# A change to a kernel

A Trainium2 kernel in raw Bass. Each change is traced through the code before it is run; then its result is given, and at the end why.

## The inputs

From the reference program:

~~~python
kernel_name = 'mk_macaron_d1_jaxref_r4_12f82f'
_drawn_inputs = setup_inputs
def setup_inputs(seed: int=0):
    np.random.seed(seed)
    _w = jnp.asarray
    def _L0_attn_setup():
        import jax, jax.numpy as jnp
        import numpy as np
        import math
        B, T, E, H = (4, 512, 256, 16)
        D = E // H
        rng = jax.random.key(seed)
        k1, k2, k3, k4, k5 = jax.random.split(rng, 5)
        scale_w = 1.0 / math.sqrt(E)
        return {'query': jax.random.normal(k1, (B, T, E), jnp.float32), 'key': jax.random.normal(k2, (B, T, E), jnp.float32), 'value': jax.random.normal(k3, (B, T, E), jnp.float32), 'in_proj_weight': jax.random.normal(k4, (3 * E, E), jnp.float32) * scale_w, 'out_proj_weight': jax.random.normal(k5, (E, E), jnp.float32) * scale_w}
    _L0_attn_in = _L0_attn_setup()
    def _L0_ffn_setup():
        import jax, jax.numpy as jnp
        import numpy as np
        E = 8
        K = 2
        D = 256
        B, N = (4, 1024)
        DC = 128
        key = jax.random.key(seed)
        ks = jax.random.split(key, 6)
        x = jax.random.normal(ks[0], (B, N, D), jnp.float32)
        cond = jax.random.normal(ks[1], (B, N, DC), jnp.float32)
        mask = jnp.ones((B, N), jnp.float32)
        W_shared = jax.random.normal(ks[2], (D, D), jnp.float32) * 0.02
        W_expert = jax.random.normal(ks[3], (D, D), jnp.float32) * 0.02
        W_gate = jax.random.normal(ks[4], (D, E - 1), jnp.float32) * 0.02
        bias = jnp.zeros((D,), jnp.float32)
        return dict(x=x, cond=cond, mask=mask, W_shared=W_shared, W_expert=W_expert, W_gate=W_gate, bias=bias)
    _L0_ffn_in = _L0_ffn_setup()
    _d = {'L0_attn_query': _L0_attn_in['query'], 'L0_attn_key': _L0_attn_in['key'], 'L0_attn_value': _L0_attn_in['value'], 'L0_attn_in_proj_weight': _L0_attn_in['in_proj_weight'], 'L0_attn_out_proj_weight': _L0_attn_in['out_proj_weight'], 'L0_ffn_cond': _L0_ffn_in['cond'], 'L0_ffn_mask': _L0_ffn_in['mask'], 'L0_ffn_W_shared': _L0_ffn_in['W_shared'], 'L0_ffn_W_expert': _L0_ffn_in['W_expert'], 'L0_ffn_W_gate': _L0_ffn_in['W_gate'], 'L0_ffn_bias': _L0_ffn_in['bias']}
    _x0 = _d['L0_attn_query']
    _d['L0_attn_query'] = jax.random.normal(jax.random.fold_in(jax.random.key(seed), 1), (8, 1024, 256), dtype=_x0.dtype)
    del _x0
    return _d
def setup_inputs(seed=0):
    import zlib
    import numpy as np
    out = dict(_drawn_inputs(seed))
    spreads = {'L0_ffn_bias': (0.0, 0.1)}
    factors = {}
    for name, (base, spread) in spreads.items():
        noise = np.random.default_rng([zlib.crc32(name.encode()), seed]).standard_normal(out[name].shape)
        drawn = base * np.exp(spread * noise) if base else spread * noise
        out[name] = jnp.asarray(drawn.astype(out[name].dtype))
    for name, factor in factors.items():
        out[name] = (out[name] * factor).astype(out[name].dtype)
    return out
~~~

## The kernel

This version passes the check below. Parts that the changes do not touch are left out, as marked.

~~~python
from contextlib import ExitStack
import concourse.bass as bass
from concourse import mybir
F32 = mybir.dt.float32
F32R = mybir.dt.float32r
BF16 = mybir.dt.bfloat16
ALU = mybir.AluOpType
ACT = mybir.ActivationFunctionType
AX = mybir.AxisListType
P = 128
B, T, E = 8, 1024, 256
H, D = 16, 16
NEXP = 7
EPS = 1e-5
CHUNK = 512
TPC = CHUNK // P
NCHUNK = B * T // CHUNK
KC = E // P
GH = 4
NG = B * H // GH
GPB = H // GH
KT = T // P
BANK = 512
YL = E + NEXP + 1
W_QK, W_V, W_SH, W_EX, W_OUT = 0, 2 * E, 3 * E, 4 * E, 4 * E + YL
WCOLS = W_OUT + E
W_FFN, W_QKV, W_PROJ = slice(W_SH, W_OUT), slice(W_QK, W_SH), slice(W_OUT, WCOLS)
SROWS = 4 * D
SROWS_M = SROWS + 2
NBUF = 3
AHEAD = 3
MASKED = -1.0e38
SLOTS = [
# ... lines 34 to 43 left out
NSLOT = len(SLOTS)
TILES = NSLOT * GH
DIAG = [[off for j, q0, n, off in s if q0 == j * P] for s in SLOTS]
DIAG_SLOTS = [s for s in range(NSLOT) if DIAG[s]]
LOW_DONE, HIGH_DONE = 4, 8
MAX_SLOTS = [
# ... lines 50 to 59 left out
EARLY = (B - 1) * H
SB = 3
M_BANK = 1
class Arena:
    def __init__(self, nc, ctx, hold=None):
        self.nc, self.ctx, self.hold = nc, ctx, hold
    def sb(self, name, shape, dt=F32):
        return self.ctx.enter_context(self.nc.sbuf_tensor(name, shape, dt))
    def sem(self, name):
        return self.ctx.enter_context(self.nc.semaphore(name))
class Chain:
    def __init__(self, eng, sem, base):
        self.eng, self.sem, self.base, self.n = eng, sem, base, 0
    def __call__(self, ins):
# ... lines 74 to 76 left out
class Hold:
    COLS = 8
    def __init__(self, ar):
        self.dve_out = ar.sb("hold_dve", [P, self.COLS])
        self.pool_out = ar.sb("hold_pool", [P, self.COLS])
# ... lines 82 to 90 left out
GATE_LINKS = 10
class Ffn:
    def __init__(self, ar, name, w, banks, zero, col=0):
        self.w, self.banks, self.hold = w, banks, ar.hold
        sb, sem = (lambda n, s, d=F32: ar.sb(f"{name}_{n}", s, d)), (lambda n: ar.sem(f"{name}_{n}"))
# ... lines 96 to 107 left out
        self.pool_chain = sem("pool_chain")
# ... lines 109 to 114 left out
    def dve_aggregate(self, dve, k, first=False):
# ... lines 116 to 121 left out
    def pool_rstd(self, pool, k, mhalf, first=False):
        ch = Chain(pool, self.pool_chain, k * 4)
        pool.wait_ge(self.mv_ready, k * TPC + TPC)
        if not first:
            pool.wait_ge(self.xn_ready, k * TPC)
        pool.tensor_tensor(self.nmean[:], self.zero[:], self.mv[:, :, 0], ALU.subtract).then_inc(self.pool_chain, 1)
        ch.n += 1
        ch(pool.tensor_scalar(self.veps[:], self.mv[:, :, 1], EPS, None, ALU.add))
        ch(pool.tensor_tensor(self.rstd[:], self.veps[:], mhalf[:], ALU.pow))
        pool.tensor_tensor(self.nbias[:], self.nmean[:], self.rstd[:], ALU.mult).then_inc(self.pool_chain, 1)
    def act_normalise(self, act, k, x, first=False, tiles=range(TPC)):
        if tiles[0] == 0:
            act.wait_ge(self.pool_chain, k * 4 + 4)
            if not first:
                act.wait_ge(self.t_ready, k * KC)
# ... lines 137 to 139 left out
    def pe_transpose(self, pe, k, ident, src=None):
        src = self.xn if src is None else src
        for ch in range(KC):
            for t in range(TPC):
                if ch == 0:
                    pe.wait_ge(self.xn_ready, k * TPC + t + 1)
                last = pe.transpose(self.banks["T"][ch][:, t * P:(t + 1) * P],
                                    src[:, t, ch * P:(ch + 1) * P], ident[:])
            last.then_inc(self.t_ready, 1)
    def act_high(self, act, k):
        for ch in range(KC):
            act.wait_ge(self.t_ready, k * KC + ch + 1)
            act.copy(self.xh[:, ch, :], self.banks["T"][ch][:]).then_inc(self.xh_ready, 1)
    def dve_low(self, dve, k):
        for ch in range(KC):
            dve.wait_ge(self.xh_ready, k * KC + ch + 1)
            dve.tensor_tensor(self.xl[:, ch, :], self.banks["T"][ch][:], self.xh[:, ch, :].bitcast(F32),
                              ALU.subtract).then_inc(self.xl_ready, 1)
# ... lines 158 to 162 left out
class Experts:
    def __init__(self, ar, name, w, banks, ln):
        self.w, self.banks, self.ln = w, banks, ln
        sb, sem = (lambda n, s, d=F32: ar.sb(f"{name}_{n}", s, d)), (lambda n: ar.sem(f"{name}_{n}"))
# ... lines 167 to 174 left out
        self.rden = sb("rden", [P, TPC])
# ... lines 176 to 184 left out
    def pe_tile(self, pe, k, t):
# ... lines 186 to 192 left out
        lh, ll = self.ln.tile(t)
# ... lines 194 to 199 left out
    def act_tile(self, act, k, t, first=False):
# ... lines 201 to 210 left out
        ch = Chain(dve, self.gate_chain, k * GATE_LINKS)
# ... lines 212 to 216 left out
        ch = Chain(dve, self.gate_chain, k * GATE_LINKS)
        ch.n = 2
# ... lines 219 to 239 left out
    def pool_xb(self, pool, k, x, hbias, first=False):
        for t in range(TPC):
            if not first:
                pool.wait_ge(self.acc_ready, k * TPC - TPC + t + 1)
            pool.tensor_tensor(self.xb[:, t, :], x[:, t, :], hbias[:], ALU.add).then_inc(self.xb_ready, 1)
class _First(int):
    pass
FIRST = _First(0)
class Ahead:
    GROUPS = 2
    STACK = 16 * 8
    def __init__(self, ar):
        self.qs = [ar.sb(f"qs{n}", [P, GH, T], F32R) for n in range(self.GROUPS)]
        self.ks = [ar.sb(f"ks{n}", [P, GH, T], F32R) for n in range(self.GROUPS)]
        self.mask = ar.sb("mask", [P, BANK])
        self.stacked = [ar.sem(f"stacked{n}") for n in range(NBUF)]
        self.ready = ar.sem("rows_ready")
    def load(self, sp, scratch, i, qs, ks, sem):
        b, gg = i // GPB, i % GPB
        for kind, dst, order in ((0, qs, (0, 0, 1, 1)), (1, ks, (0, 1, 0, 1))):
            for n, part in enumerate(order):
                src = scratch["qk_b"][bass.ds(b, 1), kind, part, bass.ds(gg, 1)]
                sp.dma_start(dst[n * D:(n + 1) * D, :, :].bitcast(F32),
                             src.rearrange("a g h d n -> d (a g h) n")).then_inc(sem, 16)
    @staticmethod
    def rows(chain, pool, qs, ks):
        chain(pool.memset(qs[SROWS:P, :, :].bitcast(F32), 0.0))
        chain(pool.memset(ks[SROWS:P, :, :].bitcast(F32), 0.0))
        chain(pool.memset(ks[SROWS:SROWS_M, :, :].bitcast(F32), 1.0))
    def pool_setup(self, pool):
        chain = Chain(pool, self.ready, 0)
        chain(pool.memset(self.mask[:], 0.0))
        diag = self.mask[:, BANK - P:BANK]
        chain(pool.affine_select(out=diag, in_=diag, compare_op=ALU.is_ge, fill=MASKED, base=0,
                                 pattern=[[-1, P]], channel_multiplier=1))
        for n in range(self.GROUPS):
            self.rows(chain, pool, self.qs[n], self.ks[n])
def stage_a(nc, psum, const, io, scratch, ahead):
    ident, mhalf, zero, hbias, wh, wl, hold = const
    with ExitStack() as ctx:
        ar = Arena(nc, ctx, hold)
        banks = {"T": psum[0:2], "F": [psum[2:4], psum[4:6]], "Q": psum[6:8]}
        x = ar.sb("a_x", [P, TPC, E])
        x1 = ar.sb("a_x1", [P, TPC, E])
        qk = ar.sb("a_qk", [P, 2 * KC, 2, CHUNK], F32R)
        v = ar.sb("a_v", [P, TPC, E])
        stage = ar.sb("a_stage", [P, KC, WCOLS])
        brow = ar.sb("a_brow", [P, E])
        ln1 = Ffn(ar, "a_ln1", (wh, wl), banks, zero)
        ln2 = Ffn(ar, "a_ln2", (wh, wl), banks, zero, 1)
        ffn = Experts(ar, "a_ffn", (wh, wl), banks, ln1)
        wf_loaded = ar.sem("wf_loaded")
        wp_loaded = ar.sem("wp_loaded")
# ... lines 293 to 295 left out
        wl_ready = ar.sem("wl_ready")
# ... lines 297 to 305 left out
        NQK, QKV = 2 * KC, 2 * KC + TPC // 2
        PROJ = [("qk", 0), ("qk", 1), ("v", 0), ("v", 1), ("qk", 2), ("qk", 3)]
        PROJ_EARLY = 3
# ... lines 309 to 311 left out
        def _(sp):
            def load_weights(names, sem):
                for name in names:
                    src, col = io["weights"][name]
                    n = src.shape[1]
                    sp.dma_start(stage[:, :, col:col + n], src.rearrange("(k p) n -> p k n", p=P)).then_inc(sem, 16)
            def load(c):
                sp.dma_start(x[:], io["x"][bass.ds(c, 1)].rearrange("a p t e -> p (a t) e")).then_inc(x_loaded, 16)
            def store_x1(c):
                sp.wait_ge(ffn.out_ready, c * TPC + TPC)
                sp.dma_start(scratch["x1"][bass.ds(c, 1)].rearrange("a p t e -> p (a t) e"), x1[:]).then_inc(x1_stored, 16)
            def store_qkv(c):
                for j in range(NQK):
                    sp.wait_ge(ql_ready, c * NQK + j + 1)
                    dst = scratch["qk"][bass.ds(c // 2, 1), j // KC, :, (j % KC) * P:(j % KC + 1) * P, bass.ds(c % 2, 1)]
                    sp.dma_start(dst.rearrange("a q r f n -> r (a q) (f n)"), qk[:, j, :, :].bitcast(F32)).then_inc(qk_stored, 16)
                sp.wait_ge(qh_ready, c * QKV + QKV)
                sp.dma_start(scratch["v"][bass.ds(c, 1)].rearrange("a t p e -> p (a t) e"), v[:]).then_inc(v_stored, 16)
            def step(c, prev, nxt2):
                if nxt2:
                    sp.wait_ge(ln1.xn_ready, c * TPC + 2 * TPC)
                    sp.wait_ge(ffn.xb_ready, c * TPC + 2 * TPC)
                    load(c + 2)
                store_x1(c)
                if prev:
                    store_qkv(c - 1)
            load(0)
            load_weights(("shared", "expert", "gate"), wf_loaded)
            sp.dma_start(brow[:], io["bias"].rearrange("(a n) -> a n", a=1).to_broadcast([P, E])).then_inc(brow_loaded, 16)
            load_weights(("qkv", "out"), wp_loaded)
            sp.wait_ge(ln1.xn_ready, TPC)
            sp.wait_ge(ffn.xb_ready, TPC)
            load(1)
            step(0, False, True)
            with sp.Fori(1, NCHUNK - 2) as c:
                step(c, True, True)
            step(NCHUNK - 2, True, False)
            step(NCHUNK - 1, True, False)
            sp.wait_ge(qk_stored, T // CHUNK * NQK * 16)
            for g in range(ahead.GROUPS):
                ahead.load(sp, scratch, g, ahead.qs[g], ahead.ks[g], ahead.stacked[g])
            store_qkv(NCHUNK - 1)
            sp.wait_ge(x1_stored, NCHUNK * 16)
            sp.wait_ge(qk_stored, NCHUNK * NQK * 16)
            sp.wait_ge(v_stored, NCHUNK * 16)
        @block.gpsimd
        def _(pool):
            pool.memset(ident[:], 0.0).then_inc(c_ready, 1)
            pool.memset(mhalf[:], -0.5).then_inc(c_ready, 1)
            pool.memset(zero[:], 0.0).then_inc(c_ready, 1)
            pool.memset(ffn.ex[:], 0.0).then_inc(c_ready, 1)
            pool.memset(stage[:, :, W_EX + E + NEXP:W_EX + YL], 0.0).then_inc(pad_ready, 1)
            pool.wait_ge(c_ready, 4)
            pool.affine_select(out=ident[:], in_=ident[:], compare_op=ALU.not_equal, fill=1.0, base=0,
                               pattern=[[-1, P]], channel_multiplier=1).then_inc(c_ready, 1)
            pool.wait_ge(x_loaded, 16)
            pool.wait_ge(b_ready, 1)
            ln1.pool_rstd(pool, 0, mhalf, first=True)
            ffn.pool_xb(pool, 0, x, hbias, first=True)
            def step(c, nxt):
                if nxt:
                    ln1.pool_rstd(pool, c + 1, mhalf)
                    ffn.pool_xb(pool, c + 1, x, hbias)
                ln2.pool_rstd(pool, c, mhalf, first=(c is FIRST))
            step(FIRST, True)
            ahead.pool_setup(pool)
            with pool.Fori(1, NCHUNK - 1) as c:
                step(c, True)
            step(NCHUNK - 1, False)
        @block.scalar
        def _(act):
            act.preload_act_table(ACT.Exp)
            def high_weights(cols):
                act.copy(wh[:, :, cols], stage[:, :, cols]).then_inc(wh_ready, 1)
            act.wait_ge(wf_loaded, 3 * 16)
            act.wait_ge(pad_ready, 1)
            high_weights(W_FFN)
            act.wait_ge(x_loaded, 16)
            ln1.act_normalise(act, 0, x, first=True)
# ... lines 391 to 402 left out
            def step(c, prev, nxt, prev_first=False):
                first = c is FIRST
                def norm2(*tiles):
                    if prev:
                        ln2.act_normalise(act, FIRST if prev_first else c - 1, x1, prev_first, tiles)
                def norm1(*tiles):
                    if nxt:
                        ln1.act_normalise(act, c + 1, x, False, tiles)
                norm2(0)
                ffn.act_tile(act, c, 0, first)
                norm2(1, 2)
                ffn.act_tile(act, c, 1, first)
                norm2(3)
                ffn.act_tile(act, c, 2, first)
                if prev:
                    ln2.act_high(act, c - 1)
                norm1(0)
                ffn.act_tile(act, c, 3, first)
                norm1(1)
                ffn.act_exp(act, c)
                norm1(2, 3)
                if prev:
                    for j in range(PROJ_EARLY):
                        high(c - 1, j, prev_first)
                if nxt:
                    ln1.act_high(act, c + 1)
                if prev:
                    for j in range(PROJ_EARLY, QKV):
                        high(c - 1, j, prev_first)
            step(FIRST, False, True)
            act.wait_ge(wp_loaded, 2 * 16)
            high_weights(W_QKV)
            high_weights(W_PROJ)
            step(1, True, True, True)
            with act.Fori(2, NCHUNK - 1) as c:
                step(c, True, True)
            step(NCHUNK - 1, True, False)
            ln2.act_normalise(act, NCHUNK - 1, x1)
            ln2.act_high(act, NCHUNK - 1)
            for j in range(QKV):
                high(NCHUNK - 1, j, False)
        @block.vector
        def _(dve):
            def low_weights(cols, n):
                dve.wait_ge(wh_ready, n)
                dve.tensor_tensor(wl[:, :, cols], stage[:, :, cols], wh[:, :, cols].bitcast(F32), ALU.subtract).then_inc(wl_ready, 1)
            def low(c, i):
                j = PROJ.index(("qk", i))
# ... lines 451 to 454 left out
            def step(c, prev, nxt):
                ffn.dve_tile(dve, c, 0)
                if nxt:
                    dve.wait_ge(x_loaded, c * 16 + 32)
                    for t in (0, 1):
                        ln1.dve_stats(dve, c + 1, t, x)
                ffn.dve_tile(dve, c, 1)
                if nxt:
                    for t in (2, 3):
                        ln1.dve_stats(dve, c + 1, t, x)
                    ln1.dve_aggregate(dve, c + 1)
                ffn.dve_tile(dve, c, 2)
                if prev:
                    ln2.dve_low(dve, c - 1)
                ffn.dve_tile(dve, c, 3)
                ffn.dve_logits(dve, c)
                ffn.dve_gate(dve, c)
                if prev:
                    low(c - 1, 0)
                    dve.wait_ge(x1_stored, c * 16)
                    dve.wait_ge(ln2.xn_ready, c * TPC)
                for t in range(TPC):
                    ffn.dve_out(dve, c, t, x1)
                    if t:
                        dve.wait_ge(ffn.out_ready, c * TPC + t)
                        ln2.dve_stats(dve, c, t - 1, x1)
                dve.wait_ge(ffn.out_ready, c * TPC + TPC)
                ln2.dve_stats(dve, c, TPC - 1, x1)
                ln2.dve_aggregate(dve, c, first=(c is FIRST))
                if prev:
                    low(c - 1, 1)
                if nxt:
                    ln1.dve_low(dve, c + 1)
                if prev:
                    low(c - 1, 2)
                    low(c - 1, 3)
# ... lines 491 to 493 left out
            ln1.dve_aggregate(dve, 0, first=True)
            low_weights(W_FFN, 1)
            dve.wait_ge(brow_loaded, 16)
            dve.tensor_scalar(hbias[:], brow[:], 0.5, None, ALU.mult).then_inc(b_ready, 1)
            ln1.dve_low(dve, 0)
            step(FIRST, False, True)
            low_weights(W_QKV, 2)
            low_weights(W_PROJ, 3)
            with dve.Fori(1, NCHUNK - 1) as c:
                step(c, True, True)
            step(NCHUNK - 1, True, False)
            ln2.dve_low(dve, NCHUNK - 1)
            for i in range(NQK):
                low(NCHUNK - 1, i)
        @block.tensor
        def _(pe):
            def qkv(c, js, first=False, last=False):
                th, tl = ln2.whole()
                for j in js:
                    kind, i = PROJ[j]
                    if j == 0:
                        pe.wait_ge(ln2.xl_ready, c * KC + KC)
                    if last:
                        pe.wait_ge(ql_ready, c * NQK)
                        pe.wait_ge(qh_ready, c * QKV)
                    elif j in (0, 2):
                        pe.wait_ge(ffn.yl_ready, c * TPC + TPC + 3 + j // 2)
                        pe.wait_ge(ffn.acc_ready, c * TPC + TPC + 3 + j // 2)
                    elif j == 4 and not first:
                        pe.wait_ge(ql_ready, c * NQK)
                    bank = proj_bank[j]
                    if kind == "qk":
                        cols = slice(W_QK + i * P, W_QK + (i + 1) * P)
                        project(pe, bank[:], [wh[:, ch, cols] for ch in range(KC)], [wl[:, ch, cols] for ch in range(KC)],
                                th, tl).then_inc(qkv_ready, 1)
                    else:
                        cols = slice(W_V, W_V + E)
                        for t in (2 * i, 2 * i + 1):
                            lh, ll = ln2.tile(t)
                            done = project(pe, bank[:, (t % 2) * E:(t % 2 + 1) * E], lh, ll,
                                           [wh[:, ch, cols] for ch in range(KC)], [wl[:, ch, cols] for ch in range(KC)])
                        done.then_inc(qkv_ready, 1)
            def step(c, prev, nxt, prev_first=False):
                if prev and not prev_first:
                    pe.wait_ge(ql_ready, c * NQK - 2 * NQK + 2)
                ffn.pe_tile(pe, c, 0)
                if prev and not prev_first:
                    pe.wait_ge(qh_ready, c * QKV - 2 * QKV + 4)
                ffn.pe_tile(pe, c, 1)
                ffn.pe_tile(pe, c, 2)
                if prev:
                    ln2.pe_transpose(pe, c - 1, ident)
                ffn.pe_tile(pe, c, 3)
                if prev:
                    qkv(c - 1, range(PROJ_EARLY), prev_first)
                if nxt:
                    ln1.pe_transpose(pe, c + 1, ident)
                if prev:
                    qkv(c - 1, range(PROJ_EARLY, QKV), prev_first)
            pe.wait_ge(c_ready, 5)
            ln1.pe_transpose(pe, 0, ident)
            pe.wait_ge(wl_ready, 1)
            step(FIRST, False, True)
            pe.wait_ge(wl_ready, 3)
            step(1, True, True, True)
            with pe.Fori(2, NCHUNK - 1) as c:
                step(c, True, True)
            step(NCHUNK - 1, True, False)
            ln2.pe_transpose(pe, NCHUNK - 1, ident)
            qkv(NCHUNK - 1, range(QKV), last=True)
def stage_b(nc, psum, const, scratch, ahead):
    ident, _, zero, *_, hold = const
    with ExitStack() as ctx:
        ar = Arena(nc, ctx, hold)
        s_bank, m_bank, o_bank = psum[0:SB], psum[SB:2 * SB], psum[2 * SB:2 * SB + 2]
        more = range(ahead.GROUPS, NBUF)
        qs = ahead.qs + [ar.sb(f"b_qs{n}", [P, GH, T], F32R) for n in more]
        ks = ahead.ks + [ar.sb(f"b_ks{n}", [P, GH, T], F32R) for n in more]
        mask, stacked, STACK = ahead.mask, ahead.stacked, ahead.STACK
        vx = [ar.sb(f"b_vx{n}", [P, KT, GH, 2 * D]) for n in range(NBUF)]
        vin = ar.sb("b_vin", [P, KT, GH * D])
# ... lines 575 to 583 left out
        rows_ready = ar.sem("b_rows_ready")
# ... lines 585 to 600 left out
        r_stored = ar.sem("b_r_stored")
        ND = len(DIAG_SLOTS)
        class Group:
            def __init__(self, r, k):
                if isinstance(r, int):
                    r, k = 0, NBUF * r + k
# ... lines 607 to 625 left out
        def _(sp):
            def load(g):
                ahead.load(sp, scratch, g.at(1) % NG, qs[g.buf], ks[g.buf], stacked[g.buf])
            def load_v(g):
                i = g.at(1)
                b, gg = i // GPB, i % GPB
                sp.dma_start(vin[:], scratch["v_b"][bass.ds(b, 1), :, :, bass.ds(gg, 1)].rearrange(
                    "a k p g n -> p (a k) (g n)")).then_inc(v_loaded, 16)
            def place_m(g):
                sp.wait_ge(m_out, g.at(1, 1))
                sp.dma_start(qs[g.buf][SROWS:SROWS_M, :, :].rearrange("r h (i p) -> r (h i) p", p=P).bitcast(F32),
                             mt[:].bitcast(F32)).then_inc(m_placed[g.buf], 16)
            def store(g, half):
                sp.wait_ge(o_out, g.at(2, half + 1))
                sp.dma_start(scratch["o"][bass.ds(g.at(1), 1), :, half].rearrange("a r n -> (a r) n"),
                             o[:, half, :]).then_inc(o_stored[half], 16)
            load_v(Group(0, 0))
            place_m(Group(0, 0))
            def step(g, last):
                if not last:
                    if g.first:
                        sp.wait_ge(rows_ready, 3 * len(more))
                    else:
                        sp.wait_ge(s_tile, g.at(TILES))
                    load(g.next(2))
                    sp.wait_ge(vx_ready, g.at(1, 1))
                    load_v(g.next(1))
                if not g.first:
                    store(g.next(-1), 1)
                if not last:
                    place_m(g.next(1))
                else:
                    for half in range(2):
                        sp.wait_ge(o_stored[half], 16 * (NG - GPB))
                    sp.dma_start(den[:], scratch["o_rows"][0:EARLY, D].rearrange("r f n -> r (f n)")).then_inc(den_loaded, 16)
                store(g, 0)
            groups(sp, step)
            sp.wait_ge(r_ready, 1)
            sp.dma_start(scratch["r"][0:EARLY, :], den[:]).then_inc(r_stored, 16)
            store(Group(0, NG - 1), 1)
            for half in range(2):
                sp.wait_ge(o_stored[half], 16 * NG)
            sp.wait_ge(r_stored, 16)
        @block.gpsimd
        def _(pool):
            ones, rows = Chain(pool, ones_ready, 0), Chain(pool, rows_ready, 0)
            for n in range(NBUF):
                ones(pool.memset(vx[n][:], 1.0))
            for n in more:
                ahead.rows(rows, pool, qs[n], ks[n])
            def expand_v(g):
                pool.wait_ge(v_loaded, g.at(16, 16))
                hold.pool(pool, ND, zero)
                pool.tensor_copy(vx[g.buf][:, :, :, 0:D],
                                 vin[:].rearrange("p k (h d) -> p k h d", h=GH)).then_inc(vx_ready, 1)
            def step(g, last):
                for s in DIAG_SLOTS:
                    pool.wait_ge(p_ready, g.at(TILES, GH * (s + 1)))
                    hold.pool(pool, DIAG_SLOTS.index(s), zero)
                    for n, off in enumerate(DIAG[s]):
                        blk = probs[:, s % NBUF, :, off:off + P]
                        ins = pool.affine_select(out=blk, in_=blk, compare_op=ALU.is_ge, fill=0.0, base=0,
                                                 pattern=[[0, GH], [1, P]], channel_multiplier=-1)
                    ins.then_inc(p_masked, 1)
                    if s == LOW_DONE and not last:
                        expand_v(g.next(1))
            expand_v(Group(0, 0))
            groups(pool, step)
        @block.scalar
        def _(act):
            def out_m(g):
                act.wait_ge(m_turned, g.at(1, 1))
                if not g.first:
                    p = g.next(-1)
                    act.wait_ge(m_placed[p.buf], p.turn(16, 16))
                act.copy(mt[:], m_bank[M_BANK][0:2 * GH * KT, 0:P]).then_inc(m_out, 1)
            def out_o(g, half):
                act.wait_ge(pv_done, g.at(NSLOT, (LOW_DONE, HIGH_DONE)[half] + 1))
                if not g.first:
                    act.wait_ge(o_stored[half], g.at(16))
                act.copy(o[:, half, :], o_bank[half][:]).then_inc(o_out, 1)
            def exp(g, s):
                if not (g.first and s < NBUF):
                    act.wait_ge(pv_done, g.at(NSLOT, s - NBUF + 1))
                for h in range(GH):
                    t = s * GH + h
                    act.wait_ge(s_tile, g.at(TILES, t + 1))
                    act.activation(probs[:, s % NBUF, h, :], s_bank[t % SB][:], ACT.Exp).then_inc(p_ready, 1)
            def step(g, last):
                for s in range(NSLOT):
                    exp(g, s)
                    if s == 2 and not g.first:
                        out_o(g.next(-1), 1)
                    if s == NSLOT - AHEAD and not last:
                        out_m(g.next(1))
                    if s == LOW_DONE + 3:
                        out_o(g, 0)
            out_m(Group(0, 0))
            groups(act, step)
            out_o(Group(0, NG - 1), 1)
# ... lines 726 to 768 left out
            def step(g, last):
                if last:
                    dve.wait_ge(den_loaded, 16)
                    dve.reciprocal(den[:], den[:]).then_inc(r_ready, 1)
                    return
                for a in range(AHEAD, NSLOT):
                    for h in range(GH):
                        maximum(g.next(1), a, h)
                next_maxima(g.next(1))
# ... lines 778 to 827 left out
            def step(g, last):
                for s in range(NSLOT):
                    for h in range(GH):
                        score_tile(g, s, h)
                        if not last:
                            a = s + AHEAD
                            if a < NSLOT:
                                max_tile(g.next(1), a, h)
                            else:
                                max_tile(g.next(2), a - NSLOT, h)
                    if s >= 2:
                        values(g, s - 2)
                    elif not g.first:
                        values(g.next(-1), NSLOT - 2 + s)
                    if s == NSLOT - AHEAD and not last:
                        turn_m(g.next(1))
# ... lines 844 to 849 left out
                if a == 0:
                    turn_m(Group(0, 0))
            pe.wait_ge(rows_ready, 3 * len(more))
            groups(pe, step)
            for s in (NSLOT - 2, NSLOT - 1):
                values(Group(0, NG - 1), s)
def stage_c(nc, psum, const, io, scratch):
    ident, mhalf, zero, hbias, wh, wl, hold = const
    with ExitStack() as ctx:
        ar = Arena(nc, ctx, hold)
        banks = {"T": psum[0:2], "F": [psum[2:4], psum[4:6]]}
        o_bank = psum[6:8]
        num = ar.sb("c_num", [P, KC, CHUNK])
        rden = ar.sb("c_rden", [P, KC, CHUNK])
        on = ar.sb("c_on", [P, KC, CHUNK])
        oh = ar.sb("c_oh", [P, KC, CHUNK], F32R)
        ol = ar.sb("c_ol", [P, KC, CHUNK], F32R)
        den = ar.sb("c_den", [P, T * H // P])
        x1 = ar.sb("c_x1", [P, TPC, E])
        x2 = ar.sb("c_x2", [P, TPC, E])
        out = ar.sb("c_out", [P, TPC, E])
        ln = Ffn(ar, "c_ln", (wh, wl), banks, zero)
        ffn = Experts(ar, "c_ffn", (wh, wl), banks, ln)
        den_loaded = ar.sem("c_den_loaded")
        r_ready = ar.sem("c_r_ready")
        r_stored = ar.sem("c_r_stored")
        o_loaded = ar.sem("c_o_loaded")
        x1_loaded = ar.sem("c_x1_loaded")
        on_ready = ar.sem("c_on_ready")
        oh_ready = ar.sem("c_oh_ready")
        ol_ready = ar.sem("c_ol_ready")
        op_ready = ar.sem("c_op_ready")
        x2_ready = ar.sem("c_x2_ready")
        stored = ar.sem("c_stored")
        c_ready = ar.sem("c_c_ready")
        LOADS = 16 * 2 * KC
        block = ctx.enter_context(nc.Block())
        @block.sync
        def _(sp):
            def load_o(c):
                b, half = c // 2, c % 2
                for ch in range(KC):
                    heads = bass.ds(b * H + ch * (H // KC), H // KC)
                    sp.dma_start(num[:, ch, :], scratch["o_rows"][heads, 0:D, bass.ds(half, 1)].rearrange(
                        "h d f n -> h d (f n)")).then_inc(o_loaded, 16)
                    sp.dma_start(rden[:, ch, :], scratch["r"][heads, bass.ds(half * CHUNK, CHUNK)].unsqueeze(1).to_broadcast(
                        [H // KC, D, CHUNK])).then_inc(o_loaded, 16)
            def load_x1(c):
                sp.dma_start(x1[:], scratch["x1"][bass.ds(c, 1)].rearrange("a p t e -> p (a t) e")).then_inc(x1_loaded, 16)
            def store(c):
                sp.wait_ge(ffn.out_ready, c * TPC + TPC)
                sp.dma_start(io["out"][bass.ds(c, 1)].rearrange("a p t e -> p (a t) e"), out[:]).then_inc(stored, 16)
            def step(c, prev2, nxt, nxt2):
                if nxt2:
                    sp.wait_ge(on_ready, c * KC + 2 * KC)
                    load_o(c + 2)
                if nxt:
                    sp.wait_ge(x2_ready, c * TPC + TPC)
                    load_x1(c + 1)
                if prev2:
                    store(c - 2)
            load_o(0)
            load_x1(0)
            sp.dma_start(den[:], scratch["o_rows"][EARLY:B * H, D].rearrange("h f (q n) -> h (f q) n", n=T * H // P)).then_inc(den_loaded, 16)
            sp.wait_ge(on_ready, KC)
            load_o(1)
            step(0, False, True, True)
            sp.wait_ge(r_ready, 1)
            sp.dma_start(scratch["r"][EARLY:B * H, :].rearrange("h (q n) -> (h q) n", n=T * H // P), den[:]).then_inc(r_stored, 16)
            sp.wait_ge(r_stored, 16)
            step(1, False, True, True)
            with sp.Fori(2, NCHUNK - 2) as c:
                step(c, True, True, True)
            step(NCHUNK - 2, True, True, False)
            step(NCHUNK - 1, True, False, False)
            store(NCHUNK - 2)
            store(NCHUNK - 1)
            sp.wait_ge(stored, NCHUNK * 16)
        @block.gpsimd
        def _(pool):
            pool.memset(ffn.ex[:], 0.0).then_inc(c_ready, 1)
            def divide(c, first=False):
                pool.wait_ge(o_loaded, c * LOADS + LOADS)
                if not first:
                    pool.wait_ge(ol_ready, c * KC)
                for ch in range(KC):
                    pool.tensor_tensor(on[:, ch, :], num[:, ch, :], rden[:, ch, :], ALU.mult).then_inc(on_ready, 1)
            def step(c, nxt, first=False):
                if nxt:
                    divide(c + 1)
                ln.pool_rstd(pool, c, mhalf, first)
                ffn.pool_xb(pool, c, x2, hbias, first)
            divide(0, True)
            step(0, True, True)
            with pool.Fori(1, NCHUNK - 1) as c:
                step(c, True)
            step(NCHUNK - 1, False)
        @block.scalar
        def _(act):
            act.wait_ge(c_ready, 1)
            def high(c, first=False):
                if not first:
                    act.wait_ge(op_ready, c * TPC)
                for ch in range(KC):
                    act.wait_ge(on_ready, c * KC + ch + 1)
                    act.copy(oh[:, ch, :], on[:, ch, :]).then_inc(oh_ready, 1)
            def step(c, prev, here, nxt, prev_first=False):
                k = FIRST if prev_first else c - 1
                def normalise(*tiles):
                    if here:
                        ln.act_normalise(act, c, x2, not prev, tiles)
                if prev:
                    ln.act_high(act, k)
                if nxt:
                    high(c + 1)
                if prev:
                    ffn.act_tile(act, k, 0, prev_first)
                    ffn.act_tile(act, k, 1, prev_first)
                normalise(0)
                if prev:
                    ffn.act_tile(act, k, 2, prev_first)
                normalise(1, 2)
                if prev:
                    ffn.act_tile(act, k, 3, prev_first)
                normalise(3)
                if prev:
                    ffn.act_exp(act, k)
            high(0, True)
            step(0, False, True, True)
            step(1, True, True, True, True)
            with act.Fori(2, NCHUNK - 1) as c:
                step(c, True, True, True)
            step(NCHUNK - 1, True, True, False)
            step(NCHUNK, True, False, False)
        @block.vector
        def _(dve):
            def low(c, ch):
                dve.wait_ge(oh_ready, c * KC + ch + 1)
                dve.tensor_tensor(ol[:, ch, :], on[:, ch, :], oh[:, ch, :].bitcast(F32),
                                  ALU.subtract).then_inc(ol_ready, 1)
            def output(c, t):
                if t == 0:
                    if not (isinstance(c, int) and c == 0):
                        dve.wait_ge(stored, c * 16)
                ffn.dve_out(dve, c, t, out)
            def step(c, prev2, prev, here, nxt):
                if here:
                    dve.wait_ge(x1_loaded, c * 16 + 16)
                    if prev:
                        dve.wait_ge(ln.xn_ready, c * TPC)
                        dve.wait_ge(ffn.xb_ready, c * TPC)
                for t in range(TPC):
                    if here:
                        dve.wait_ge(op_ready, c * TPC + t + 1)
                        dve.tensor_tensor(x2[:, t, :], o_bank[t % 2][:, (t // 2) * E:(t // 2 + 1) * E], x1[:, t, :],
                                          ALU.add).then_inc(x2_ready, 1)
                    if prev2 and t == 0:
                        ffn.dve_gate(dve, c - 2)
                    if here:
                        dve.wait_ge(x2_ready, c * TPC + t + 1)
                        ln.dve_stats(dve, c, t, x2)
                    if prev and t == 1:
                        ln.dve_low(dve, c - 1)
                if here:
                    ln.dve_aggregate(dve, c, not prev)
                if prev2:
                    output(c - 2, 0)
                for t in range(TPC):
                    if prev2 and t + 1 < TPC:
                        output(c - 2, t + 1)
                    if prev:
                        if prev2:
                            dve.wait_ge(ffn.out_ready, c * TPC - 2 * TPC + t + 1)
                        ffn.dve_tile(dve, c - 1, t)
                    if nxt and t < KC:
                        low(c + 1, t)
                if prev:
                    ffn.dve_logits(dve, c - 1)
            for ch in range(KC):
                low(0, ch)
            step(0, False, False, True, True)
            dve.wait_ge(den_loaded, 16)
            dve.reciprocal(den[:], den[:]).then_inc(r_ready, 1)
            step(1, False, True, True, True)
            step(2, True, True, True, True)
            with dve.Fori(3, NCHUNK - 1) as c:
                step(c, True, True, True, True)
            step(NCHUNK - 1, True, True, True, False)
            step(NCHUNK, True, True, False, False)
            step(NCHUNK + 1, True, False, False, False)
        @block.tensor
        def _(pe):
            def project_out(c, later, tiles):
                if tiles[0] == 0:
                    pe.wait_ge(ol_ready, c * KC + KC)
                    if later:
                        pe.wait_ge(x2_ready, c * TPC)
                cols = slice(W_OUT, W_OUT + E)
                for t in tiles:
                    if t >= 2:
                        pe.wait_ge(x2_ready, c * TPC + t - 1)
                    toks = slice(t * P, (t + 1) * P)
                    project(pe, o_bank[t % 2][:, (t // 2) * E:(t // 2 + 1) * E],
                            [oh[:, ch, toks] for ch in range(KC)], [ol[:, ch, toks] for ch in range(KC)],
                            [wh[:, ch, cols] for ch in range(KC)],
                            [wl[:, ch, cols] for ch in range(KC)]).then_inc(op_ready, 1)
            def step(c, prev, here=True, prev_first=False):
                k = FIRST if prev_first else c - 1
                if here:
                    project_out(c, prev, [0])
                if prev:
                    ln.pe_transpose(pe, k, ident)
                if here:
                    project_out(c, prev, range(1, TPC))
                if prev:
                    for t in range(TPC):
                        ffn.pe_tile(pe, k, t)
            step(0, False)
            step(1, True, prev_first=True)
            with pe.Fori(2, NCHUNK) as c:
                step(c, True)
            step(NCHUNK, True, here=False)
def macaron(nc, x, wqkv_t, wsh_t, wex_t, wgate, wout_t, bias, out):
    scr_qk = nc.dram_tensor("scr_qk", [B, 2, 2, E, T // CHUNK, CHUNK], F32).ap()
    scr_v = nc.dram_tensor("scr_v", [NCHUNK, TPC, P, E], F32).ap()
    scr_x1 = nc.dram_tensor("scr_x1", [NCHUNK, P, TPC, E], F32).ap()
    scr_o = nc.dram_tensor("scr_o", [NG, P, 2, CHUNK], F32).ap()
    scr_r = nc.dram_tensor("scr_r", [B * H, T], F32).ap()
    scratch = {
        "qk": scr_qk,
        "qk_b": scr_qk.rearrange("b k q (g h d) f n -> b k q g h d (f n)", g=GPB, h=GH),
        "v": scr_v,
        "v_b": scr_v.rearrange("(b f) t p (g n) -> b (f t) p g n", f=2, g=GPB),
        "x1": scr_x1,
# ... lines 1084 to 1087 left out
    io = {
        "x": x.rearrange("(c t p) e -> c p t e", t=TPC, p=P),
        "out": out.rearrange("(c t p) e -> c p t e", t=TPC, p=P),
        "weights": {"qkv": (wqkv_t, W_QK), "shared": (wsh_t, W_SH), "expert": (wex_t, W_EX), "gate": (wgate, W_EX + E),
                    "out": (wout_t, W_OUT)},
        "bias": bias,
    }
    with ExitStack() as ctx:
        ar = Arena(nc, ctx)
        psum = [ctx.enter_context(nc.psum_tensor(f"bank{n}", [P, BANK], F32)) for n in range(8)]
        ident = ar.sb("ident", [P, P])
        mhalf = ar.sb("mhalf", [P, TPC])
        zero = ar.sb("zero", [P, TPC])
        hbias = ar.sb("hbias", [P, E])
        wh = ar.sb("wh", [P, KC, WCOLS], F32R)
        wl = ar.sb("wl", [P, KC, WCOLS], F32R)
        const = (ident, mhalf, zero, hbias, wh, wl, Hold(ar))
        with ExitStack() as both:
            ahead = Ahead(Arena(nc, both))
            stage_a(nc, psum, const, io, scratch, ahead)
            stage_b(nc, psum, const, scratch, ahead)
        stage_c(nc, psum, const, io, scratch)
def kernel(**inputs):
    import numpy as np
    import concourse.bacc as bacc
    from concourse.bass_utils import run_bass_kernel_spmd
    x = np.asarray(inputs["L0_attn_query"])
    arrays = {
# ... lines 1116 to 1125 left out
    args = [nc.dram_tensor(n, a.shape, mybir.dt.from_np(a.dtype), kind="ExternalInput").ap() for n, a in arrays.items()]
    out = nc.dram_tensor("out", [B * T, E], F32, kind="ExternalOutput").ap()
# ... lines 1128 to 1131 left out
~~~

## The check

Each version is built for the chip and then run in the instruction-level simulator with its race detector on. The run must end, and the outputs must be finite and agree with the reference within bounds. A version can fail by a data race, a semaphore race, a deadlock, NaN or inf, wrong values, a read of memory that it has not written, or a refusal by the build. The simulator fills memory that was never written with NaN and refuses most reads of bytes that still belong to an earlier tile.

## Change 1, to the kernel above

~~~diff
--- before.py
+++ after.py
@@ -266,14 +266,34 @@
         chain(pool.memset(qs[SROWS:P, :, :].bitcast(F32), 0.0))
         chain(pool.memset(ks[SROWS:P, :, :].bitcast(F32), 0.0))
         chain(pool.memset(ks[SROWS:SROWS_M, :, :].bitcast(F32), 1.0))
-    def pool_setup(self, pool):
+    def pool_mask(self, pool):
         chain = Chain(pool, self.ready, 0)
         chain(pool.memset(self.mask[:], 0.0))
         diag = self.mask[:, BANK - P:BANK]
         chain(pool.affine_select(out=diag, in_=diag, compare_op=ALU.is_ge, fill=MASKED, base=0,
                                  pattern=[[-1, P]], channel_multiplier=1))
-        for n in range(self.GROUPS):
-            self.rows(chain, pool, self.qs[n], self.ks[n])
+    def pool_rows(self, pool, n):
+        self.rows(Chain(pool, self.ready, 2 + 3 * n), pool, self.qs[n], self.ks[n])
+class First:
+    LOADS = 16 * 2 * KC
+    def __init__(self, ar):
+        self.num = ar.sb("num", [P, KC, CHUNK])
+        self.rden = ar.sb("rden", [P, KC, CHUNK])
+        self.x1 = ar.sb("x1", [P, TPC, E])
+        self.o_loaded = ar.sem("o_loaded")
+        self.x1_loaded = ar.sem("x1_loaded")
+    def load_num(self, sp, scratch, c):
+        for ch in range(KC):
+            heads = bass.ds(c // 2 * H + ch * (H // KC), H // KC)
+            sp.dma_start(self.num[:, ch, :], scratch["o_rows"][heads, 0:D, bass.ds(c % 2, 1)].rearrange(
+                "h d f n -> h d (f n)")).then_inc(self.o_loaded, 16)
+    def load_rden(self, sp, scratch, c):
+        for ch in range(KC):
+            heads = bass.ds(c // 2 * H + ch * (H // KC), H // KC)
+            sp.dma_start(self.rden[:, ch, :], scratch["r"][heads, bass.ds(c % 2 * CHUNK, CHUNK)].unsqueeze(1).to_broadcast(
+                [H // KC, D, CHUNK])).then_inc(self.o_loaded, 16)
+    def load_x1(self, sp, scratch, c):
+        sp.dma_start(self.x1[:], scratch["x1"][bass.ds(c, 1)].rearrange("a p t e -> p (a t) e")).then_inc(self.x1_loaded, 16)
 def stage_a(nc, psum, const, io, scratch, ahead):
     ident, mhalf, zero, hbias, wh, wl, hold = const
     with ExitStack() as ctx:
@@ -343,13 +363,14 @@
             sp.wait_ge(ffn.xb_ready, TPC)
             load(1)
             step(0, False, True)
-            with sp.Fori(1, NCHUNK - 2) as c:
+            with sp.Fori(1, NCHUNK - 1 - ahead.GROUPS) as c:
                 step(c, True, True)
-            step(NCHUNK - 2, True, False)
-            step(NCHUNK - 1, True, False)
             sp.wait_ge(qk_stored, T // CHUNK * NQK * 16)
             for g in range(ahead.GROUPS):
+                c = NCHUNK - 1 - ahead.GROUPS + g
+                step(c, True, c < NCHUNK - 2)
                 ahead.load(sp, scratch, g, ahead.qs[g], ahead.ks[g], ahead.stacked[g])
+            step(NCHUNK - 1, True, False)
             store_qkv(NCHUNK - 1)
             sp.wait_ge(x1_stored, NCHUNK * 16)
             sp.wait_ge(qk_stored, NCHUNK * NQK * 16)
@@ -374,10 +395,16 @@
                     ffn.pool_xb(pool, c + 1, x, hbias)
                 ln2.pool_rstd(pool, c, mhalf, first=(c is FIRST))
             step(FIRST, True)
-            ahead.pool_setup(pool)
-            with pool.Fori(1, NCHUNK - 1) as c:
+            pool.wait_ge(ln2.pool_chain, 4)
+            ahead.pool_mask(pool)
+            step(1, True)
+            pool.wait_ge(ln2.pool_chain, 8)
+            ahead.pool_rows(pool, 0)
+            with pool.Fori(2, NCHUNK - 1) as c:
                 step(c, True)
             step(NCHUNK - 1, False)
+            pool.wait_ge(ln2.pool_chain, 4 * NCHUNK)
+            ahead.pool_rows(pool, 1)
         @block.scalar
         def _(act):
             act.preload_act_table(ACT.Exp)
@@ -417,6 +444,10 @@
                 if prev:
                     ln2.act_high(act, c - 1)
                 norm1(0)
+                if first:
+                    act.wait_ge(wp_loaded, 2 * 16)
+                    high_weights(W_QKV)
+                    high_weights(W_PROJ)
                 ffn.act_tile(act, c, 3, first)
                 norm1(1)
                 ffn.act_exp(act, c)
@@ -430,9 +461,6 @@
                     for j in range(PROJ_EARLY, QKV):
                         high(c - 1, j, prev_first)
             step(FIRST, False, True)
-            act.wait_ge(wp_loaded, 2 * 16)
-            high_weights(W_QKV)
-            high_weights(W_PROJ)
             step(1, True, True, True)
             with act.Fori(2, NCHUNK - 1) as c:
                 step(c, True, True)
@@ -468,6 +496,8 @@
                     ln2.dve_low(dve, c - 1)
                 ffn.dve_tile(dve, c, 3)
                 ffn.dve_logits(dve, c)
+                if c is FIRST:
+                    low_weights(W_QKV, 2)
                 ffn.dve_gate(dve, c)
                 if prev:
                     low(c - 1, 0)
@@ -497,7 +527,6 @@
             dve.tensor_scalar(hbias[:], brow[:], 0.5, None, ALU.mult).then_inc(b_ready, 1)
             ln1.dve_low(dve, 0)
             step(FIRST, False, True)
-            low_weights(W_QKV, 2)
             low_weights(W_PROJ, 3)
             with dve.Fori(1, NCHUNK - 1) as c:
                 step(c, True, True)
@@ -513,6 +542,8 @@
                     kind, i = PROJ[j]
                     if j == 0:
                         pe.wait_ge(ln2.xl_ready, c * KC + KC)
+                        if first:
+                            pe.wait_ge(wl_ready, 3)
                     if last:
                         pe.wait_ge(ql_ready, c * NQK)
                         pe.wait_ge(qh_ready, c * QKV)
@@ -554,14 +585,13 @@
             ln1.pe_transpose(pe, 0, ident)
             pe.wait_ge(wl_ready, 1)
             step(FIRST, False, True)
-            pe.wait_ge(wl_ready, 3)
             step(1, True, True, True)
             with pe.Fori(2, NCHUNK - 1) as c:
                 step(c, True, True)
             step(NCHUNK - 1, True, False)
             ln2.pe_transpose(pe, NCHUNK - 1, ident)
             qkv(NCHUNK - 1, range(QKV), last=True)
-def stage_b(nc, psum, const, scratch, ahead):
+def stage_b(nc, psum, const, scratch, ahead, chunk):
     ident, _, zero, *_, hold = const
     with ExitStack() as ctx:
         ar = Arena(nc, ctx, hold)
@@ -658,14 +688,17 @@
                     for half in range(2):
                         sp.wait_ge(o_stored[half], 16 * (NG - GPB))
                     sp.dma_start(den[:], scratch["o_rows"][0:EARLY, D].rearrange("r f n -> r (f n)")).then_inc(den_loaded, 16)
+                    chunk.load_num(sp, scratch, 0)
+                    chunk.load_x1(sp, scratch, 0)
                 store(g, 0)
             groups(sp, step)
             sp.wait_ge(r_ready, 1)
             sp.dma_start(scratch["r"][0:EARLY, :], den[:]).then_inc(r_stored, 16)
+            sp.wait_ge(r_stored, 16)
+            chunk.load_rden(sp, scratch, 0)
             store(Group(0, NG - 1), 1)
             for half in range(2):
                 sp.wait_ge(o_stored[half], 16 * NG)
-            sp.wait_ge(r_stored, 16)
         @block.gpsimd
         def _(pool):
             ones, rows = Chain(pool, ones_ready, 0), Chain(pool, rows_ready, 0)
@@ -853,19 +886,18 @@
             groups(pe, step)
             for s in (NSLOT - 2, NSLOT - 1):
                 values(Group(0, NG - 1), s)
-def stage_c(nc, psum, const, io, scratch):
+def stage_c(nc, psum, const, io, scratch, chunk):
     ident, mhalf, zero, hbias, wh, wl, hold = const
     with ExitStack() as ctx:
         ar = Arena(nc, ctx, hold)
         banks = {"T": psum[0:2], "F": [psum[2:4], psum[4:6]]}
         o_bank = psum[6:8]
-        num = ar.sb("c_num", [P, KC, CHUNK])
-        rden = ar.sb("c_rden", [P, KC, CHUNK])
+        num, rden, x1, LOADS = chunk.num, chunk.rden, chunk.x1, chunk.LOADS
+        o_loaded, x1_loaded = chunk.o_loaded, chunk.x1_loaded
         on = ar.sb("c_on", [P, KC, CHUNK])
         oh = ar.sb("c_oh", [P, KC, CHUNK], F32R)
         ol = ar.sb("c_ol", [P, KC, CHUNK], F32R)
         den = ar.sb("c_den", [P, T * H // P])
-        x1 = ar.sb("c_x1", [P, TPC, E])
         x2 = ar.sb("c_x2", [P, TPC, E])
         out = ar.sb("c_out", [P, TPC, E])
         ln = Ffn(ar, "c_ln", (wh, wl), banks, zero)
@@ -873,8 +905,6 @@
         den_loaded = ar.sem("c_den_loaded")
         r_ready = ar.sem("c_r_ready")
         r_stored = ar.sem("c_r_stored")
-        o_loaded = ar.sem("c_o_loaded")
-        x1_loaded = ar.sem("c_x1_loaded")
         on_ready = ar.sem("c_on_ready")
         oh_ready = ar.sem("c_oh_ready")
         ol_ready = ar.sem("c_ol_ready")
@@ -882,20 +912,12 @@
         x2_ready = ar.sem("c_x2_ready")
         stored = ar.sem("c_stored")
         c_ready = ar.sem("c_c_ready")
-        LOADS = 16 * 2 * KC
         block = ctx.enter_context(nc.Block())
         @block.sync
         def _(sp):
             def load_o(c):
-                b, half = c // 2, c % 2
-                for ch in range(KC):
-                    heads = bass.ds(b * H + ch * (H // KC), H // KC)
-                    sp.dma_start(num[:, ch, :], scratch["o_rows"][heads, 0:D, bass.ds(half, 1)].rearrange(
-                        "h d f n -> h d (f n)")).then_inc(o_loaded, 16)
-                    sp.dma_start(rden[:, ch, :], scratch["r"][heads, bass.ds(half * CHUNK, CHUNK)].unsqueeze(1).to_broadcast(
-                        [H // KC, D, CHUNK])).then_inc(o_loaded, 16)
-            def load_x1(c):
-                sp.dma_start(x1[:], scratch["x1"][bass.ds(c, 1)].rearrange("a p t e -> p (a t) e")).then_inc(x1_loaded, 16)
+                chunk.load_num(sp, scratch, c)
+                chunk.load_rden(sp, scratch, c)
             def store(c):
                 sp.wait_ge(ffn.out_ready, c * TPC + TPC)
                 sp.dma_start(io["out"][bass.ds(c, 1)].rearrange("a p t e -> p (a t) e"), out[:]).then_inc(stored, 16)
@@ -905,11 +927,9 @@
                     load_o(c + 2)
                 if nxt:
                     sp.wait_ge(x2_ready, c * TPC + TPC)
-                    load_x1(c + 1)
+                    chunk.load_x1(sp, scratch, c + 1)
                 if prev2:
                     store(c - 2)
-            load_o(0)
-            load_x1(0)
             sp.dma_start(den[:], scratch["o_rows"][EARLY:B * H, D].rearrange("h f (q n) -> h (f q) n", n=T * H // P)).then_inc(den_loaded, 16)
             sp.wait_ge(on_ready, KC)
             load_o(1)
@@ -1102,11 +1122,12 @@
         wh = ar.sb("wh", [P, KC, WCOLS], F32R)
         wl = ar.sb("wl", [P, KC, WCOLS], F32R)
         const = (ident, mhalf, zero, hbias, wh, wl, Hold(ar))
+        chunk = First(ar)
         with ExitStack() as both:
             ahead = Ahead(Arena(nc, both))
             stage_a(nc, psum, const, io, scratch, ahead)
-            stage_b(nc, psum, const, scratch, ahead)
-        stage_c(nc, psum, const, io, scratch)
+            stage_b(nc, psum, const, scratch, ahead, chunk)
+        stage_c(nc, psum, const, io, scratch, chunk)
 def kernel(**inputs):
     import numpy as np
     import concourse.bacc as bacc
~~~

### Trace

**Step 1. Hunks in order.**
- `Ahead.pool_setup` splits into `pool_mask` (`ready` 1..2) and `pool_rows(n)` (base `2 + 3 * n`).
- New class `First`: SBUF `num`, `rden`, `x1`; semaphores `o_loaded`, `x1_loaded`; three loaders.
- Stage A sync: the loop ends at `NCHUNK - 1 - GROUPS`; two unrolled steps alternate with `ahead.load`; the last step follows.
- Stage A pool: step 1 is peeled; mask and rows are spread out behind waits on `ln2.pool_chain`.
- Stage A scalar: `high_weights(W_QKV)` and `(W_PROJ)` move into the first step, before `act_tile(3)`.
- Stage A vector: `low_weights(W_QKV, 2)` moves between `dve_logits` and `dve_gate` of the first step.
- Stage A tensor: `wl_ready >= 3` moves into `qkv` at `j == 0`, `first`.
- Stage B sync: `load_num`, `load_x1` in the last step; the `r_stored` wait moves forward and `load_rden` follows it.
- Stage C: uses the shared buffers; its chunk-0 loads go away. `macaron` creates `First(ar)` before `Ahead`.

**Step 2. Sync loop of stage A.** NCHUNK = 8·1024/512 = 16. Before: step 0, loop 1..13 with `nxt2` true, then 14 and 15 with it false. After: step 0, `Fori(1, 13)` covers 1..12, then g = 0 gives c = 13 with `c < 14` true, loading chunk 15; g = 1 gives c = 14, false; then 15. Every chunk is loaded, stored and followed by `store_qkv(c - 1)` exactly once, in the old order.

**Step 3. Is batch 0 complete in `scr_qk` when `ahead.load` runs?** The wait is for 2·4·16 = 128. It now stands after step 12, where `store_qkv(11)` has been issued, so 48 DMAs = 768 counts exist at most. Chunks 0 and 1 are the first 8 DMAs. Could later DMAs fill the count? That depends on how `qk` is reused; the scalar `high` that guards it is left out. The wait remains ten chunks behind the newest store, and `store_qkv` for each chunk waits `ql_ready` for rewritten `qk` data. Groups 0 and 1 have `i // GPB` = 0, so only batch 0 is read, while the stores still to come write chunks 12..15, batches 6 and 7. The DRAM ranges are disjoint.

**Step 4. `ahead.load` against the pool memsets.** `load` fills `dst[n * D:(n + 1) * D]`, n = 0..3, partitions 0..63. `rows` memsets 64..127. With `pool_rows(pool, 1)` now at the very end of stage A, both may be in flight together, but they touch different partitions. `place_m` writes partitions 64..65 only in stage B's block.

**Step 5. `ready` counts.** Mask: 1, 2. `pool_rows(0)`: base 2, reaching 3, 4, 5. `pool_rows(1)`: base 5, reaching 6, 7, 8. The old single chain also ended at 8. `Chain.__call__` is left out; the bases equal the counts already reached, so a wait on base + n names the same value as before. The overlapping memsets of `ks` (64..127, then 64..65) stay in one chain.

**Step 6. New pool waits.** `ln2.pool_rstd` for k = 0 takes `ln2.pool_chain` to 4, k = 1 to 8, k = 15 to 64 = `4 * NCHUNK`. Each wait follows its own increments on this queue. The peeled `step(1, True)` does `ln1` k = 2, `xb` 2, `ln2` k = 1 with `first` false: exactly the former first loop trip. `Fori(2, 15)` covers 2..14, then 15. No cycle arises: the scalar and vector engines never wait for rows or mask in the printed stage A code.

**Step 7. Scalar weights inside the first step.** `first = c is FIRST` is bound at the top of `step`, and only the FIRST call enters. `wp_loaded >= 32` needs the `qkv` and `out` DMAs, issued before the sync queue's first wait, so it always arrives. Does the write of `wh` meet tensor reads still running for `pe_tile(0, t)`? The copies write columns 0..767 and 1288..1543; the FFN matmuls belong to columns 768..1287. `pe_tile`'s operand lines are left out, but before this change the tensor engine ran that step with only `W_FFN` written, behind `wl_ready >= 1`, so its operands must lie there. Interleaved columns already coexist in `stage`, where DMAs fill `W_QKV` while `W_FFN` is copied out.

**Step 8. Vector side.** `low_weights(W_QKV, 2)` waits `wh_ready >= 2`. The scalar engine reaches that after `norm1(0)`, which needs `ln1` aggregate of chunk 1; the vector engine issues that before `dve_tile(2)`, earlier than the new wait. The cycle therefore does not close. The inserted subtraction touches only `wl`, `stage`, `wh`; `gate_chain` keeps its numbers, since neither helper's increments change. `wl_ready` is then 2, and 3 after the first step.

**Step 9. Removed tensor wait.** The first reader of `wl` QKV columns is `qkv(0, ..., prev_first)` in `step(1, True, True, True)`. Its j = 0 comes first and meets `if first: pe.wait_ge(wl_ready, 3)`. The second call, j = 3..5, is later on the same queue. `pe_tile(1, t)` needs only FFN columns, held by `wl_ready >= 1`. The vector engine produces 3 before its loop, with no need for chunk 0's projection. `W_PROJ` is first read in stage C.

**Step 10. Space and names.** `First` adds 3·4096 = 12288 bytes. Stage A's printed buffers: constants about 26.3 KB, First 12.3, Ahead 67.6, stage tensors 42.0, in all about 148 KB before the partly left-out `Ffn` and `Experts` buffers. Stage B's printed ones come to about 187 KB with estimated `probs`, `o`, `den`. The Trainium skill's SBUF page gives about 208 KiB usable (about 213 KB). Neither total can be formed exactly; room appears to remain. `num`, `rden`, `x1` clash with no printed name.

**Step 11. `load_num(0)` in stage B.** It reads rows 0..15 of `o_rows`, half 0. The waits just above demand 16·28 = 448 on both `o_stored`. `out_o` waits `o_stored[half] >= g.at(16)` before refilling `o`, so a store starts only after its predecessors landed; the count cannot be filled by strangers. Heads 0..15 are groups 0..3, within 28. `load_x1(0)` reads DRAM finished by stage A's `x1_stored >= 256`.

**Step 12. `load_rden(0)`.** It reads `r[0:16, 0:512]`, written by the DMA into rows 0..111. Are two DMAs on one queue ordered? The Trainium skill's DMA page says they are not; the code closes this with `sp.wait_ge(r_stored, 16)` immediately before. Reciprocal needs `den_loaded`, issued earlier, so the moved wait cannot block. Stage B's later `store(Group(0, 31), 1)` has inputs independent of it.

**Step 13. Counts across the block.** Stage B gives `o_loaded` 2·16 + 2·16 = 64 = `LOADS`; `divide(0)` waits 64. These loads may still be in flight when stage B ends, but buffers and semaphores belong to the outer `ar`, so nothing reuses them. `load_o(1)` waits `on_ready >= 2`, both reads finished. `x1_loaded` is 16, wanted 16; the next load follows `x2_ready >= 4`. Chunk 0 needs no row from `EARLY` upward, so stage C's second reciprocal write does not concern it.

**Step 14. Weighing.** No printed line breaks an order or a count. The riskiest new access is the `rden` load of just-written `scr_r`, closed by the forward-moved `r_stored` wait; next is early `wh`/`wl` writing, closed by disjoint columns and the `wl_ready >= 3` wait at j = 0. Residual doubt lies in SBUF space and the left-out helpers. The forecast is a pass.

Verdict before the run: it passes the check (chance of passing: 88 in 100).

### Result

The version passed the check.

## Why change 1 passed

A near version failed with a data race:

~~~text
RaceCondition: Serialization hazard (Pool instruction with Q7 core 4 writing SBUF partitions 64-79 then Pool instruction with Q7 core 0 writing SBUF partitions 64-79): the earlier instruction is Pool instruction #45 and engine Pool is only synchronized with Pool instructions through #44 when the current instruction issues; two Q7 cores both reading, or both writing, the same 16 SBUF partitions at the same time can corrupt data and hang the Pool engine (seen on trn2 hardware). Make the Pool engine wait for the earlier instruction's completion before it issues the current one.
Earlier instruction:
[cut]
~~~

From that version to this one (the hunks that bear on the fault; 14 others are left out):

~~~diff
--- before.py
+++ after.py
@@ -375,10 +396,13 @@
                 ln2.pool_rstd(pool, c, mhalf, first=(c is FIRST))
             step(FIRST, True)
+            pool.wait_ge(ln2.pool_chain, 4)
             ahead.pool_mask(pool)
             step(1, True)
+            pool.wait_ge(ln2.pool_chain, 8)
             ahead.pool_rows(pool, 0)
             with pool.Fori(2, NCHUNK - 1) as c:
                 step(c, True)
             step(NCHUNK - 1, False)
+            pool.wait_ge(ln2.pool_chain, 4 * NCHUNK)
             ahead.pool_rows(pool, 1)
         @block.scalar
~~~

The fragile place is the pool queue of stage A. `pool_rstd` ends with a `tensor_tensor` into `nbias` that increments `pool_chain`, and no wait follows it there. It starts at partition 0, so core 4 writes partitions 64-79. `pool_rows` then begins with `memset(qs[SROWS:P, ...])`. SROWS is 64 and cores count from the start partition, so core 0 writes 64-79.

The passing version puts `pool.wait_ge(ln2.pool_chain, 8)` between them, and `4 * NCHUNK` = 64 before `pool_rows(pool, 1)`. Each value is reached only when the latest `nbias` write has completed. The near version lacks these waits and the one for 4. Its message names exactly core 4, then core 0, on 64-79. The pair is likely the `nbias` write of `step(1, True)` and the first memset of `pool_rows(pool, 0)`; the message does not name them.

The original kernel ran the rows after the mask instructions. Those start at partition 0 like `nbias`, and chained waits likely followed each (`Chain.__call__` is left out), so the mask shielded the rows. Splitting the setup removed that shield. The rule comes from the message. The Trainium skill's GPSIMD page adds that consecutive Pool instructions are no barrier between cores.

On a chip. No chip run of this version is shown, and a pass in the simulator leaves that open.

The trace in hindsight. The forecast was right. 

Step 6 handled the deciding waits, recounting 4, 8 and 64 correctly, but asked only whether they could be met, not what they prevent. Step 4 compared the row memsets with DMAs and never with the preceding Pool write. Step 14 ranked the `rden` load as riskiest; its closing `r_stored` wait is real, but the core overlap went unseen.

Step 5 rests on the left-out `Chain.__call__`, step 7 partly on unseen `pe_tile` operands, step 3 on the unseen `high`, and step 10 on estimated sizes. The pass settles the open space doubt and, for the simulator, the column split of `wh` and `wl`.

To carry over. When Pool instructions are moved or split, compare each one's start partition with that of its new predecessor; if the starts differ and the partitions overlap, look for a wait on the predecessor's completion, even when the buffers are unrelated.
